# A change to a kernel

A Trainium2 kernel in raw Bass. Each change is traced through the code before it is run; then its result is given, and at the end why.

## The inputs

From the reference program:

~~~python
kernel_name = 'mk_gps_d1_gnn_r8_19b7ab'
~~~

The reference program's inputs, by name, type and shape:

~~~text
x: float32 [2500, 256]
src: int32 [42500]
dst: int32 [42500]
edge_attr_18: float32 [42500, 18]
edge_attr_256: float32 [42500, 256]
edge_attr_54: float32 [42500, 54]
L0_gnn_w_f1a: float32 [54, 64]
L0_gnn_w_f1b: float32 [64, 256]
L0_gnn_w_f2a: float32 [18, 64]
L0_gnn_w_f2b: float32 [64, 256]
L0_gnn_c1_wl: float32 [256, 256]
L0_gnn_c1_bl: float32 [256]
L0_gnn_c1_wr: float32 [256, 256]
L0_gnn_c2_wl: float32 [256, 256]
L0_gnn_c2_bl: float32 [256]
L0_gnn_c2_wr: float32 [256, 256]
L0_gnn_lin1_w: float32 [256, 256]
L0_gnn_lin1_b: float32 [256]
L0_gnn_lin2_w: float32 [256, 256]
L0_gnn_lin2_b: float32 [256]
L0_gnn_cat_w: float32 [512, 256]
L0_gnn_cat_b: float32 [256]
L0_gnn_gn_w: float32 [256]
L0_gnn_gn_b: float32 [256]
L0_gnn_gn_ms: float32 [256]
L0_mix_wq: float32 [256, 256]
L0_mix_bq: float32 [256]
L0_mix_wk: float32 [256, 256]
L0_mix_bk: float32 [256]
L0_mix_wv: float32 [256, 256]
L0_mix_bv: float32 [256]
L0_mix_wo: float32 [256, 256]
L0_mix_bo: float32 [256]
L0_ffn_W_gat: float32 [256, 16]
L0_ffn_att_src: float32 [4, 4]
L0_ffn_att_dst: float32 [4, 4]
L0_ffn_b_gat: float32 [16]
L0_ffn_ln_gamma: float32 [16]
L0_ffn_ln_beta: float32 [16]
L0_ffn_W1: float32 [4, 256, 512]
L0_ffn_b1: float32 [4, 512]
L0_ffn_W2: float32 [4, 512, 256]
L0_ffn_b2: float32 [4, 256]
L0_ffn_edge_index: int32 [2, 131072]
~~~

## The kernel

This version passes the check below. Parts that the changes do not touch are left out, as marked.

~~~python
from contextlib import ExitStack
import numpy as np
import concourse.bass as bass
from concourse import mybir
ALU = mybir.AluOpType
ACT = mybir.ActivationFunctionType
F32 = mybir.dt.float32
BF16 = mybir.dt.bfloat16
I32 = mybir.dt.int32
F22 = mybir.dt.float32r
AX = mybir.AxisListType.X
RMAX = bass.bass_isa.ReduceOp.max
P = 128
N = 2500
C = 256
NB = 125
T = N // NB
NW = 500
NC = N // NW
BW = NW // NB
E1 = 42500
CT = 7
CH = P * CT
NCH = 48
WIN = 64
NWIN = NCH
DEPTH = 3
KV = 4
FT = 4
IDX = 6
AHEAD = 2
MIXER = 8 * NC
FOLDS = 5
BY_POOL = 3
E2 = 131072
EC = E2 // P
HEADS, NEXP = 4, 4
HE = HEADS * NEXP
TS = HE + HEADS
TD = 2 * HEADS
G = 8
ROUNDS = 12
LEAD = 3
STEPS = NC * (NEXP - 1)
DW = 500
DH = N // DW
QUADS = (6, 5, 6, 5)
SAFE = 16.0
SORT_BLOCKS = (0, 5, 5, 5, 0)
SORTED = sum(SORT_BLOCKS)
EVEN = 72
TAIL = 8 * SORTED - EVEN
KCAP = EC + 4 * G
LOWER = 32
UPPER = -(-N // LOWER)
RCOLS = 4 * sum(QUADS)
CCOLS = RCOLS * ROUNDS
HID = 512
HM = HID // P
HALF = NW // 2
MAGIC = 12582912.0
EPS = 1e-5
class Steps:
    def __init__(self, eng, sem):
        self.eng, self.sem, self.base, self.k = eng, sem, 0, 0
    def did(self, ins):
        ins.then_inc(self.sem, 1)
        self.k += 1
    def settle(self):
        self.eng.wait_ge(self.sem, self.base + self.k)
    def then(self, ins):
        self.did(ins)
        self.settle()
    def restart(self, base):
        self.base, self.k = base, 0
def build(nc, x, src, dst, ea54, ea256, edges, wf1aT, wf1b, wlrT, lin, catw, vecs,
          wkv, bkv, wq, wo, wgat, atts, attd, bgat, lng, lnb,
          w1, b1, w2, b2, out):
    with ExitStack() as ctx:
        def sb(name, shape, dt=F32):
            return ctx.enter_context(nc.sbuf_tensor(name, shape, dt))
        def sem(name):
            return ctx.enter_context(nc.semaphore(name))
        psum = ctx.enter_context(nc.psum_tensor("psum", [P, 8, 512], F32))
        bank = [psum[:, i, :] for i in range(8)]
        xn_rows_d = nc.dram_tensor("xn_rows", [N, C], F32).ap()
        source_rows_d = nc.dram_tensor("source_rows", [N, TS], F32).ap()
        dest_rows_d = nc.dram_tensor("dest_rows", [N, TD], F32).ap()
        tails_d = nc.dram_tensor("tails", [2 * P, TAIL], F32).ap()
        counts_d = nc.dram_tensor("counts", [UPPER, LOWER], F32).ap()
        segment_maxima_d = nc.dram_tensor("segment_maxima", [N, HEADS], F32).ap()
# ... lines 92 to 96 left out
        both = sb("both_windows", [P, WIN])
# ... lines 98 to 107 left out
        NCOL = 14
# ... lines 109 to 126 left out
        srci = sb("srci", [P, IDX, CT], I32)
# ... lines 128 to 134 left out
        fraw = shared[:, 8 * P:8 * P + 2 * FT * P]
        feat = [fraw[:, FT * P * i:FT * P * i + FT * P].rearrange("p (t e) -> p t e", t=FT) for i in range(2)]
        parts = sb("parts", [P, 2 * CH], F22)
        wf = sb("filter_weights", [P, C])
        last_weights = sb("last_weights", [P, C])
        TU = 2 * DH * TS + DW
        values = [parts[:, TU * i:TU * i + 2 * DH * TS].rearrange("p (k d v) -> p k d v", k=2, d=DH) for i in range(2)]
        digit = [parts[:, TU * i + 2 * DH * TS:TU * i + TU] for i in range(2)]
        LOW = 20608
        low = sb("low", [P, LOW])
        HIGH = 13440
        high = sb("high", [P, HIGH])
        def cut(buf, off, *shape, dt=None):
            n = int(np.prod(shape))
            v = buf[:, off:off + n]
            if dt is not None:
                v = v.bitcast(dt)
                if dt == BF16:
                    shape = shape[:-1] + (shape[-1] * 2,)
            if len(shape) == 1:
                return v
            names = "abcd"[:len(shape)]
            return v.rearrange(f"p ({' '.join(names)}) -> p {' '.join(names)}",
                               **{c: s for c, s in zip(names[1:], shape[1:])})
        HTW = N + WIN
# ... lines 160 to 184 left out
        Y = cut(low, 0, T, NEXP, C)
# ... lines 186 to 193 left out
        gate = [m[:, :, C:2 * C] for m in msgs]
# ... lines 195 to 201 left out
        HT = cut(high, o, 2, N)
        rows2 = cut(high, o, T, C); o += T * C
        L = cut(high, o, 4, NW); o += 4 * NW
        KEYS = HIGH - EC
# ... lines 206 to 233 left out
        GATS = o
# ... lines 235 to 264 left out
        def col(i, mm):
            return cols[:, 2 * i + mm:2 * i + mm + 1]
# ... lines 267 to 303 left out
        normaliser_taken = sem("normaliser_taken")
        normaliser_inverted = sem("normaliser_inverted")
        attention_normalised = sem("attention_normalised")
        mix_taken = sem("mix_taken")
        destinations_loaded = sem("destinations_loaded")
        windows_measured = sem("windows_measured")
        reduced_over_partitions = sem("reduced_over_partitions")
        window_bases_ready = sem("window_bases_ready")
        gate_loaded = [sem(f"gate_loaded{i}") for i in range(DEPTH)]
        indices_loaded = [sem(f"indices_loaded{i}") for i in range(IDX)]
        features_loaded = [sem(f"features_loaded{i}") for i in range(2)]
        sources_gathered = [[sem(f"sources_gathered{i}_{h}") for h in range(2)] for i in range(DEPTH)]
        windows_selected = sem("windows_selected")
        filters_multiplied = sem("filters_multiplied")
        first_messages_ready = sem("first_messages_ready")
        sources_filtered = sem("sources_filtered")
        gates_squared = sem("gates_squared")
        messages_ready = sem("messages_ready")
        windows_moved = sem("windows_moved")
        messages_summed = sem("messages_summed")
        window_copied = sem("window_copied")
        window_transposed = sem("window_transposed")
# ... lines 326 to 391 left out
        ROWS = (slice(0, 112), slice(112, NB))
        def over(v, *shape):
            return v.unsqueeze(len(shape) - 1).broadcast_to(shape)
        @block.sync
        def _(sp):
# ... lines 397 to 404 left out
            sp.dma_start(cols[:, 0:2 * CMU], vecs).then_inc(weights_loaded[2], 16)
            sp.dma_start(high[:, 3 * CT * 2 * C + 2 * CT * WIN:][:, 0:6 * C].rearrange("p (w k n) -> p w k n", w=3, k=2),
                         wlrT[0:3].rearrange("w (k p) n -> p w k n", p=P)).then_inc(weights_loaded[2], 16)
            for k in range(2):
# ... lines 409 to 412 left out
            sp.dma_start(cat_s, catw.rearrange("(k p) n -> p k n", p=P)).then_inc(weights_loaded[3], 16)
            sp.dma_start(b1c[:, :], b1).then_inc(weights_loaded[3], 16)
            for g in range(NC):
                if g < BY_POOL:
                    sp.wait_ge(rows_normalised_by_pool, BW * (g + 1))
                else:
                    sp.wait_ge(rows_normalised, BW * (g + 1 - BY_POOL))
                for b in ROWS:
                    sp.dma_start(xn_v[b, BW * g:BW * g + BW, :], rows_n[b, BW * g:BW * g + BW, :]).then_inc(rows_stored, 16)
            for j in range(AHEAD):
                sp.dma_start(srci[:, j, :], src[j]).then_inc(indices_loaded[j], 16)
            sp.wait_ge(window_bases_ready, 1)
            npass = sp.value_load(celli[0:1, 0:1], min_val=1, max_val=N // WIN + 1)
            with sp.Fori(0, npass) as p:
                with sp.Fori(0, NCH // IDX) as i:
                    for j in range(IDX):
                        q = p * NCH + i * IDX + j
                        c = i * IDX + j
                        sp.wait_ge(filters_multiplied, q * 2 + 2)
                        ft = ea54[bass.ds(c, 1)].rearrange("o f t p -> (o f) t p")
                        for r, first, part in ((0, 0, slice(0, 2)), (64, 1, slice(1, 3))):
                            sp.dma_start(feat[j % 2][r:r + 54].rearrange("f (a b) p -> f a (b p)", b=2),
                                         ft[:, first:first + 6, :].rearrange("f (a b) p -> f a b p", b=3)[:, :, part, :]
                                         .rearrange("f a b p -> f a (b p)")).then_inc(features_loaded[j % 2], 16)
                        sp.wait_ge(messages_summed, q * 2 + 2)
                        a = (j + AHEAD) % IDX
                        sp.dma_start(srci[:, a, :], src[bass.ds(c + AHEAD, 1)].rearrange("o p t -> (o p) t")
                                     ).then_inc(indices_loaded[a], 16)
                        sp.dma_start(gate[j % DEPTH], ea256[bass.ds(c, 1)].rearrange("o p (t c) -> (o p) t c", t=CT)
                                     ).then_inc(gate_loaded[j % DEPTH], 16)
            sp.wait_ge(messages_summed, npass * (2 * NCH) + 2 * DEPTH)
            sp.dma_start(esrc, edges[0].rearrange("(p c) -> p c", p=P)).then_inc(second_edges_loaded, 16)
            sp.dma_start(edst, edges[1].rearrange("(p c) -> p c", p=P)).then_inc(second_edges_loaded, 16)
            for e in range(2):
                if e == 1:
                    sp.wait_ge(windows_measured, 3)
                sp.dma_start(W1s[e], w1[e].rearrange("(k p) n -> p k n", p=P)).then_inc(expert_weights_loaded[e], 16)
                sp.dma_start(W2s[e], w2[e].rearrange("(k p) n -> p k n", p=P)).then_inc(expert_weights_loaded[e], 16)
            sp.wait_ge(tails_sorted, 1)
            for i in range(2):
                sp.dma_start(tails_d[P * i:P * i + P, :], kbuf[:, EVEN:EVEN + TAIL]).then_inc(tails_stored, 16)
            sp.wait_ge(tails_stored, 32)
            skewed = bass.AP(tails_d.tensor, 0, [[TAIL, P], [2 * TAIL + 1, TAIL]])
            sp.dma_start(tail, skewed, allow_slow_non_contiguous=True).then_inc(tails_loaded, 16)
            sp.wait_ge(sum_by_feature_ready, NC)
            sp.dma_start(wg[:, :, 0:HE], wgat.rearrange("(k p) n -> p k n", p=P)).then_inc(gat_vectors_loaded, 16)
            sp.dma_start(attb[:, 0:HE], atts.partition_broadcast(P)).then_inc(gat_vectors_loaded, 16)
            sp.dma_start(attb[:, HE:2 * HE], attd.partition_broadcast(P)).then_inc(gat_vectors_loaded, 16)
            for i, v in enumerate((bgat, lng, lnb)):
                sp.dma_start(bgb[:, HE * i:HE * i + HE], v.partition_broadcast(P)).then_inc(gat_vectors_loaded, 16)
            sp.dma_start(b2b, b2.rearrange("e c -> (e c)").partition_broadcast(P)).then_inc(gat_vectors_loaded, 16)
# ... lines 464 to 467 left out
            wide = sp.value_load(celli[0:1, 3:4], min_val=0, max_val=1)
            with sp.If(wide):
                sp.dma_start(ssrc, edges[0].rearrange("(p c) -> p c", p=P)).then_inc(slow_edges_loaded, 16)
                sp.dma_start(sdst, edges[1].rearrange("(p c) -> p c", p=P)).then_inc(slow_edges_loaded, 16)
# ... lines 472 to 487 left out
            sp.dma_start(node_counts[0:NB], counts_d.rearrange("a b -> (a b)")[0:N].rearrange("(t p) -> p t", p=NB),
                         allow_slow_non_contiguous=True).then_inc(counts_loaded, 16)
            for g in range(NC):
                sp.wait_ge(rows_finished, g + 1)
# ... lines 492 to 495 left out
        def _(pool):
# ... lines 497 to 500 left out
            pool.iota(iota[:, :], pattern=[[1, DW]], base=0, channel_multiplier=0,
                      allow_small_or_imprecise_dtypes=True).then_inc(constants_made, 1)
            for g in range(BY_POOL):
                pool.wait_ge(scale_ready, g + 1)
# ... lines 505 to 507 left out
            pool.memset(low[:, T * C:4 * HTW], 0.0).then_inc(sums_region_cleared, 1)
            pool.wait_ge(windows_measured, 1)
            pool.partition_all_reduce(ared[:, :], small[:, :], P, RMAX).then_inc(reduced_over_partitions, 1)
            pool.wait_ge(rows_stored, 32 * NC)
            pool.wait_ge(window_bases_ready, 1)
            npass = pool.value_load(celli[0:1, 0:1], min_val=1, max_val=N // WIN + 1)
            with pool.Fori(0, npass) as p:
                with pool.Fori(0, NCH // IDX) as i:
                    for j in range(IDX):
                        pool.wait_ge(indices_loaded[j], (p * (NCH // IDX) + i) * 16 + 16)
                        for h, tiles in enumerate((range(0, 4), range(4, CT))):
                            pool.wait_ge(messages_summed, p * (2 * NCH) + i * (2 * IDX) + (2 * j + h + 1))
                            pool.sem_inc(waits_passed, 1)
                            for t in tiles:
                                pool.indirect_dma_start(
                                    gath[j % DEPTH][:, t, :], None, xn_rows_d,
                                    bass.IndirectOffsetOnAxis(ap=srci[:, j, t:t + 1], axis=0)
                                ).then_inc(sources_gathered[j % DEPTH][h], 16)
            pool.wait_ge(windows_measured, 2)
            pool.partition_all_reduce(ared[:, 0:1], small[:, 0:1], P, RMAX).then_inc(reduced_over_partitions, 1)
            pool.iota(digit_quads, pattern=[[1, UPPER], [0, 4]], base=0, channel_multiplier=0,
                      allow_small_or_imprecise_dtypes=True).then_inc(digits_ready, 1)
            pool.wait_ge(logits_reduced, 1)
            pool.partition_all_reduce(logit_ends_all[:, 0:9], logit_ends[:, 0:9], P, RMAX).then_inc(reduced_over_partitions, 1)
            pool.wait_ge(span_compared, 1)
            wide = pool.value_load(celli[0:1, 3:4], min_val=0, max_val=1)
            with pool.If(wide):
                pool.wait_ge(tables_stored, 32)
                with pool.Fori(0, EC) as c:
                    pool.wait_ge(slow_sources_ready, c + 1)
                    pool.sem_inc(waits_passed, 1)
                    pool.indirect_dma_start(srow, None, source_rows_d,
                                            bass.IndirectOffsetOnAxis(ap=sidx, axis=0)).then_inc(slow_sources_gathered, 16)
                pool.wait_ge(slow_maxima_by_partition, 1)
                pool.partition_all_reduce(max_reduced, max_table_flat, P, RMAX).then_inc(slow_maxima_reduced, 1)
# ... lines 543 to 545 left out
            def gathers(r, b):
                pool.wait_ge(round_indices_ready, r + 1)
                pool.sem_inc(waits_passed, 1)
                for t in range(G):
                    pool.indirect_dma_start(sources[b][:, t, :], None, source_rows_d,
                                            bass.IndirectOffsetOnAxis(ap=index[b][:, 0, t:t + 1], axis=0)).then_inc(round_gathered[b], 16)
                    pool.indirect_dma_start(dests[b][:, t, :], None, dest_rows_d,
                                            bass.IndirectOffsetOnAxis(ap=index[b][:, 1, t:t + 1], axis=0)).then_inc(round_gathered[b], 16)
            for r in range(ROUNDS):
                gathers(r, r % 2)
            with pool.Fori(0, rem) as r:
                gathers(r + ROUNDS, ROUNDS % 2)
            with pool.Fori(0, NC) as n:
                for h in range(2):
                    pool.wait_ge(last_expert_taken, n * 2 + (h + 1))
                    v = Y[0:NB, bass.ds(n * BW + 2 * h, 2), NEXP - 1, :]
                    pool.tensor_tensor(v, v, b2b[0:NB, C * (NEXP - 1):].unsqueeze(1).broadcast_to((NB, 2, C)),
                                       ALU.add).then_inc(last_expert_biased, 1)
        @block.tensor
        def _(pe):
            pe.wait_ge(constants_made, 1)
            def turn_rows(rows, g, used, banks):
                for k in range(2):
                    u = used + 2 * g + k
                    if 2 * g + k >= len(banks):
                        pe.wait_ge(transposes_copied, u - len(banks) + 1)
                    for b in range(BW):
                        ins = pe.transpose(banks[(2 * g + k) % len(banks)][:, NB * b:NB * b + NB],
                                           rows[0:NB, BW * g + b, P * k:P * k + P], ident[0:NB, 0:NB])
                    ins.then_inc(rows_transposed, 1)
            for g in range(NC):
# ... lines 577 to 581 left out
                if g == BY_POOL - 1:
                    pe.wait_ge(weights_loaded[1], 16 * 2)
                    pe.matmul(bank[4][0:54, 0:C], wf1[0:64, 0:54], wf1[0:64, 54:54 + C],
                              start=True, stop=True).then_inc(filter_folded, 1)
            pe.wait_ge(weights_loaded[0], 16 * 2)
            def kv_sum(t):
                pe.wait_ge(k_feature_ready, t + 1)
                for c in range(2):
                    ins = pe.matmul(bank[6 + c][:, 0:C], rows_n[0:NB, t, P * c:P * c + P], kexp[0:NB, t % KV, :],
                                    start=(t == 0), stop=(t == T - 1))
                ins.then_inc(kv_summed, 1)
# ... lines 593 to 618 left out
            def fold(p, w):
                if w:
                    pe.wait_ge(folds_copied, p * 4 + w)
                else:
                    pe.wait_ge(key_sums_taken, 2)
                    pe.wait_ge(mix_taken, p * (2 * NC) + 2)
                for mm in range(2):
                    for k in range(2):
                        ins = pe.matmul(bank[7][:, C * mm:C * mm + C], wlr[w][k][:, P * mm:P * mm + P],
                                        linw[:, w // 2, k, :], start=(k == 0), stop=(k == 1))
                ins.then_inc(folds_multiplied, 1)
            def fold_biases(p):
                pe.wait_ge(folds_copied, p * 4 + 4)
                for b in range(2):
                    for mm in range(2):
                        for k in range(2):
                            ins = pe.matmul(bank[7][:, 2 * b + mm:1 + 2 * b + mm], linw[:, b, k, P * mm:P * mm + P],
                                            col(CBL1 + b, k), start=(k == 0), stop=(k == 1))
                ins.then_inc(biases_multiplied, 1)
            def mixer(p, i):
# ... lines 639 to 648 left out
                elif k in (4, 6):
                    pe.wait_ge(attention_normalised, m * 2 + (k // 2 + 1))
                else:
                    pe.wait_ge(mix_taken, m * 2 + 3)
                if k < 2:
# ... lines 654 to 656 left out
                elif k < 6:
                    c = k // 2 - 1
                    ins = pe.matmul(bank[7][:, 0:NW], kvbd[:, c, 1 - k % 2, :], q_feature[c], start=True, stop=True)
                else:
                    mm = k - 6
                    for kk in range(2):
# ... lines 663 to 665 left out
            def job(p, c):
                if c < FOLDS - 1:
                    fold(p, c)
                elif c == FOLDS - 1:
                    fold_biases(p)
                elif c < FOLDS + MIXER:
                    mixer(p, c - FOLDS)
            pe.wait_ge(constants_made, 3)
            pe.wait_ge(window_bases_ready, 1)
            npass = pe.value_load(celli[0:1, 0:1], min_val=1, max_val=N // WIN + 1)
            def filters(q, use, j, h):
                if h == 0:
                    pe.wait_ge(features_loaded[j % 2], use * 32 + 32)
                pe.wait_ge(messages_ready, q * 2 + (h + 1))
                for t, r, slot in (((0, 0, 0), (2, 64, 0), (1, 0, 1), (3, 64, 1)),
                                   ((4, 0, 3), (5, 64, 2), (6, 64, 3)))[h]:
                    s = t + h
                    ins = pe.matmul(bank[2 + s // 2][:, C * (s % 2):C * (s % 2) + C],
                                    feat[j % 2][r:r + 54, slot, :], wf[r:r + 54, :], start=True, stop=True)
                ins.then_inc(filters_multiplied, 1)
            def sums(q, j, h):
                if h == 0:
                    pe.wait_ge(window_copied, q + 1)
                    pe.wait_ge(windows_selected, q + 1)
                pe.wait_ge(messages_ready, q * 2 + (h + 3))
                for t in (range(0, 4), range(4, CT))[h]:
                    g = slice(WIN * (t % 2), WIN * (t % 2) + WIN)
                    ins = pe.matmul(bank[j % 2][g, :], sel[j % 2][:, t, :], msgs[j % DEPTH][:, t, :],
                                    start=(t < 2), stop=(t >= CT - 2), skip_group_check=True)
                ins.then_inc(messages_summed, 1)
            def turn_window(v, w):
                pe.wait_ge(window_copied, v + 3)
                pe.wait_ge(window_added, v + 2)
                for f in range(4):
                    ins = pe.matmul(bank[6][:, WIN * f:WIN * f + WIN], wsum[w % 2][:, P * f:P * f + P], both[:, :],
                                    start=True, stop=True)
                ins.then_inc(window_transposed, 1)
            with pe.Fori(0, npass) as p:
                for h in range(2):
                    filters(p * NCH, p * (NCH // 2), 0, h)
                for c in range(NCH):
                    for h in range(2):
                        if c + 1 < NCH:
                            filters(p * NCH + (c + 1), p * (NCH // 2) + (c + 1) // 2, c + 1, h)
                        sums(p * NCH + c, c, h)
                    if c:
                        turn_window(p * NWIN + (c - 1), c - 1)
                    job(p, c)
                turn_window(p * NWIN + (NCH - 1), NCH - 1)
            with pe.Fori(0, NC) as n:
                for u in range(4):
                    pe.wait_ge(dense_biased, n * 4 + (u + 1))
                    for k in range(2):
                        pe.matmul(bank[u][:, 0:NW], folded[:, u - u % 2 + 1, k, P * (u % 2):P * (u % 2) + P],
                                  xT[:, k, bass.ds(n * NW, NW)], start=(k == 0), stop=False)
                pe.wait_ge(window_added, npass * NWIN + 2)
                pe.sem_inc(waits_passed, 1)
                for u in range(4):
                    for k in range(2):
                        ins = pe.matmul(bank[u][:, 0:NW], folded[:, u - u % 2, k, P * (u % 2):P * (u % 2) + P],
                                        hT[:, u - u % 2 + k, bass.ds(n * NW, NW)], start=False, stop=(k == 1))
                    ins.then_inc(dense_multiplied, 1)
                pe.wait_ge(cat_taken, n * 2 + 2)
# ... lines 729 to 735 left out
            def turn_back(g):
                pe.wait_ge(sum_by_feature_ready, g + 1)
                for t in range(BW * g, BW * g + BW):
                    if t >= 4:
                        pe.wait_ge(sum_rows_ready, t - 3)
                    for k in range(2):
                        ins = pe.transpose(bank[t % 4][0:NB, P * k:P * k + P], mixT[:, k, NB * t:NB * t + NB],
                                           ident[:, :])
                    ins.then_inc(sum_transposed, 1)
            def table(g):
                pe.wait_ge(transposes_copied, 2 * NC + 2 * g + 2)
                for t in range(BW * g, BW * g + BW):
                    for k in range(2):
                        ins = pe.matmul(bank[4][0:NB, 24 * t:24 * t + 24], xT[:, k, NB * t:NB * t + NB], wg[:, k, :],
                                        start=(k == 0), stop=(k == 1))
                return ins
# ... lines 752 to 769 left out
            def tile_sums(r, i):
                pe.wait_ge(outer_ready, r * G + (i + 1))
                for k in range(2):
                    ins = pe.matmul(bank[6][0:DH * TS, 0:DW], values[i % 2][:, k].rearrange("p d v -> p (d v)"),
                                    digit[i % 2], start=False, stop=True, skip_group_check=True)
                ins.then_inc(outer_summed, 1)
            def quarter(r, k):
                pe.wait_ge(counts_ready, r * 4 + (k + 1))
                for t in range(QUADS[k]):
                    ins = pe.matmul(bank[7][:, 0:4 * UPPER], lower_hot[k % 2][:, t].rearrange("p a s -> p (a s)"),
                                    upper_hot[k % 2][:, t].rearrange("p a s -> p (a s)"),
                                    start=False, stop=True, skip_group_check=True)
                ins.then_inc(counts_summed, 1)
                tile_sums(r, 2 * k)
                tile_sums(r, 2 * k + 1)
            def hidden(e, n, r, part):
                for mm in part:
                    pe.wait_ge(hidden_ready, r * HM + (mm + 1))
                    for k in range(2):
                        ins = pe.matmul(bank[mm][:, 0:NW], W1s[e % 2][:, k, P * mm:P * mm + P],
                                        xT[:, k, bass.ds(n * NW, NW)], start=(k == 0), stop=(k == 1))
                    ins.then_inc(hidden_multiplied, 1)
            def results(e, r, part):
                for k in part:
                    pe.wait_ge(hidden_ready, r * HM + (k + 5))
                    for b in range(BW):
                        ins = pe.matmul(bank[4 + b // 2][0:NB, C * (b % 2):C * (b % 2) + C], hid[:, k, NB * b:NB * b + NB],
                                        W2s[e % 2][:, k, :], start=(k == 0 and b % 2 == 0), stop=(k == HM - 1),
                                        skip_group_check=True)
                    if k == HM - 1:
                        ins.then_inc(expert_multiplied, 1)
            def step(e, n, with_round=True):
                r = n + e * NC
                hidden(e, n, r, (0, 1))
# ... lines 804 to 849 left out
        def _(act):
# ... lines 851 to 868 left out
            def deviation(k, g):
                b = slice(BW * g, BW * g + BW)
                act.wait_ge(stats_ready, NC * k + g + 1)
                act.activation(sd[0:NB, b], mv[0:NB, b, 1], ACT.Sqrt, bias=epsc[0:NB, :]).then_inc(deviation_ready, 1)
            def turned(g, used, banks):
                for k in range(2):
                    act.wait_ge(rows_transposed, used + 2 * g + k + 1)
                    act.copy(xT[:, k, NW * g:NW * g + NW],
                             banks[(2 * g + k) % len(banks)][:, 0:NW]).then_inc(transposes_copied, 1)
# ... lines 878 to 886 left out
            act.wait_ge(filter_folded, 1)
            act.copy(wf[0:54, :], bank[4][0:54, 0:C])
            act.copy(wf[64:118, :], bank[4][0:54, 0:C]).then_inc(filter_copied, 1)
            turned(3, 0, bank[0:4])
            turned(4, 0, bank[0:4])
# ... lines 892 to 895 left out
            def copy_fold(p, w):
                act.wait_ge(folds_multiplied, p * 4 + (w + 1))
                act.copy(folded[:, w, :, :].rearrange("p a b -> p (a b)"), bank[7]).then_inc(folds_copied, 1)
# ... lines 899 to 902 left out
            def mixer(p, i):
# ... lines 904 to 911 left out
                elif k < 6:
                    act.wait_ge(mix_taken, m * 2 + 2)
                    act.activation(att[:, k // 2 - 1, :], bank[7][:, 0:NW], ACT.Identity,
                                   bias=tinyc[:, :]).then_inc(normaliser_taken, 1)
                else:
                    act.activation(mixT[:, k - 6, NW * n:NW * n + NW], bank[7][:, 0:NW], ACT.Identity,
                                   bias=col(CBO, k - 6)).then_inc(mix_taken, 1)
            act.wait_ge(window_bases_ready, 1)
            npass = act.value_load(celli[0:1, 0:1], min_val=1, max_val=N // WIN + 1)
            def select(p, c, j):
                q = p * NCH + c
                act.wait_ge(messages_summed, q * 2 + 4)
                for t in range(CT):
                    ins = act.activation(sel[j][:, t, :], iota[:, 0:WIN], ACT.Abs,
                                         bias=nrel[:, bass.ds(c, 1), t:t + 1].rearrange("p o t -> p (o t)"))
                ins.then_inc(scalar_steps, 1)
                act.wait_ge(scalar_steps, q + 1)
                act.activation(sel[j], sel[j], ACT.Relu, bias=onec[:, :], scale=-1.0).then_inc(windows_selected, 1)
            def square(p, c, h):
                ts = (slice(0, 4), slice(4, CT))[h]
                act.wait_ge(first_messages_ready, (p * NCH + c) * 2 + (h + 1))
                act.activation(gate[c % DEPTH][:, ts, :], gate[c % DEPTH][:, ts, :], ACT.Square).then_inc(gates_squared, 1)
            def copy_window(p, w, b):
                act.wait_ge(messages_summed, p * (2 * NCH) + 2 * (w + 1 + DEPTH))
                act.wait_ge(window_transposed, p * NWIN + (w + 1))
                act.copy(wsum[b], bank[b]).then_inc(window_copied, 1)
            with act.Fori(0, npass) as p:
                act.wait_ge(windows_moved, p + 1)
                select(p, 0, 0)
# ... lines 941 to 943 left out
                for c in range(NCH):
# ... lines 945 to 953 left out
                    if c + 2 < NCH:
                        select(p, c + 2, c % 2)
            act.wait_ge(messages_summed, npass * (2 * NCH) + 2 * DEPTH)
            with act.Fori(0, NC) as n:
                act.wait_ge(cat_multiplied, n * 2 + 2)
                for u in range(4):
# ... lines 960 to 962 left out
                for mm in range(2):
                    act.wait_ge(cat_multiplied, n * 2 + (mm + 3))
                    act.activation(HT[:, mm, bass.ds(n * NW, NW)], bank[4 + mm][:, 0:NW], ACT.Identity,
                                   bias=col(CCAT, mm)).then_inc(cat_taken, 1)
            act.wait_ge(graphnorm_steps, 1)
# ... lines 968 to 980 left out
            def exponents(r):
                act.wait_ge(logits_ready, r + 1)
                act.activation(weighted[:, :, HE:TS], edge_logit, ACT.Exp).then_inc(exponents_ready, 1)
            def gelus(e, r):
                act.wait_ge(expert_multiplied, r + 1)
                for mm in range(HM):
                    act.wait_ge(hidden_multiplied, r * HM + (mm + 1))
                    act.activation(hid[:, mm, :], bank[mm][:, 0:NW],
                                   ACT.Gelu, bias=b1c[:, e * HM + mm:e * HM + mm + 1]).then_inc(hidden_ready, 1)
# ... lines 990 to 997 left out
            def last_gelus(n):
                gelus(NEXP - 1, STEPS + n)
            def last_results(n):
                act.wait_ge(expert_multiplied, STEPS + n + 2)
                for h in range(2):
                    act.copy(Y[0:NB, n * BW + 2 * h:n * BW + 2 * h + 2, NEXP - 1, :],
                             bank[4 + h][0:NB, :].rearrange("p (b c) -> p b c", b=2)).then_inc(last_expert_taken, 1)
# ... lines 1005 to 1025 left out
        def _(dve):
# ... lines 1027 to 1036 left out
            dve.wait_ge(constants_made, 2)
            TT(both[:, :], ident[:, 0:WIN], ident[:, WIN:2 * WIN], ALU.add).then_inc(constants_made, 1)
            def measure_windows():
                dve.wait_ge(destinations_loaded, 16)
                st.then(dve.tensor_copy(nrel[:, :, :], nrel[:, :, :].bitcast(I32)))
                st.did(dve.tensor_reduce(small[:, 0:NWIN], nrel_w, AX, ALU.min))
                dve.tensor_reduce(small[:, NWIN:2 * NWIN], nrel_w, AX, ALU.max)
                st.settle()
                dve.tensor_scalar(small[:, 0:NWIN], small[:, 0:NWIN], -1.0, None, ALU.mult).then_inc(windows_measured, 1)
            def measure(rows, g):
                for t in range(BW * g, BW * g + BW):
                    st.did(dve.bn_stats(stats[0:NB, t, :], rows[0:NB, t, :]))
                st.settle()
                for t in range(BW * g, BW * g + BW):
                    ins = dve.bn_aggr(mv[0:NB, t, :], stats[0:NB, t, :])
                ins.then_inc(stats_ready, 1)
            def scale(k, g):
                b = slice(BW * g, BW * g + BW)
                dve.wait_ge(deviation_ready, NC * k + g + 1)
                dve.reciprocal(rs[0:NB, b], sd[0:NB, b]).then_inc(scale_ready, 1)
            def normalise(rows, out_rows, k, g):
                scale(k, g)
                dve.wait_ge(scale_ready, NC * k + g + 1)
                for t in range(BW * g, BW * g + BW):
                    TS1(out_rows[0:NB, t, :], rows[0:NB, t, :], mv[0:NB, t, 0:1], rs[0:NB, t:t + 1],
                        ALU.subtract, ALU.mult).then_inc(rows_normalised, 1)
# ... lines 1063 to 1072 left out
            def place_windows():
                dve.wait_ge(reduced_over_partitions, 1)
                st.did(TT(nrel_w, nrel_w, over(ared[:, 0:NWIN], P, NWIN, CT), ALU.add))
                st.then(TT(small[:, 0:NWIN], ared[:, NWIN:2 * NWIN], ared[:, 0:NWIN], ALU.add))
                st.then(dve.tensor_reduce(cellf[:, 0:1], small[:, 0:NWIN], AX, ALU.max))
                st.then(dve.tensor_copy(celli[:, 0:1], cellf[:, 0:1]))
                st.then(TS1(celli[:, 1:2], celli[:, 0:1], WIN.bit_length() - 1, None, ALU.arith_shift_right))
                st.did(TS1(celli[:, 0:1], celli[:, 1:2], 1.0, None, ALU.add))
                st.did(TS1(nrel[:, :, :], nrel[:, :, :], -1.0, None, ALU.mult))
                st.did(TS1(basef[:, :], ared[0:1, 0:NWIN], -1.0, None, ALU.mult))
                st.settle()
                dve.tensor_copy(basei[:, :], basef[:, :]).then_inc(window_bases_ready, 1)
            dve.wait_ge(weights_loaded[0], 16 * 2)
            def key_map(t):
                dve.wait_ge(k_exponent, t + 1)
                STT(kexp[0:NB, t % KV, :], kexp[0:NB, t % KV, :], 1.0, kraw[0:NB, t % KV, :],
                    ALU.min, ALU.add).then_inc(k_feature_ready, 1)
                dve.wait_ge(k_feature_ready, t + 1)
                if t:
                    dve.wait_ge(keys_summed, t)
                    TT(key_sum[0:NB, :], key_sum[0:NB, :], kexp[0:NB, t % KV, :], ALU.add).then_inc(keys_summed, 1)
                else:
                    dve.tensor_copy(key_sum[0:NB, :], kexp[0:NB, 0, :]).then_inc(keys_summed, 1)
# ... lines 1096 to 1125 left out
            def take_biases(p):
                dve.wait_ge(biases_multiplied, p + 1)
                TT(fbias[:, :], bank[7][:, 0:4], cols[:, 2 * CLB1:2 * CLB1 + 4], ALU.add).then_inc(biases_folded, 1)
# ... lines 1129 to 1139 left out
                    c = k // 2 - 1
                    dve.wait_ge(normaliser_inverted, m * 2 + (c + 1))
                    dve.wait_ge(mixer_multiplied, p * MIXER + (i + 1))
                    TT(att[:, c, :], bank[7][:, 0:NW], att[:, c, :], ALU.mult).then_inc(attention_normalised, 1)
            def second_half(i):
                c = i % 8 // 2 - 1
                dve.reciprocal(att[:, c, HALF:NW], att[:, c, HALF:NW]).then_inc(normaliser_inverted, 1)
            npass = dve.value_load(celli[0:1, 0:1], min_val=1, max_val=N // WIN + 1)
            v0 = st.base + st.k
            halves = (slice(0, 4), slice(4, CT))
            banks = (psum[:, 2:4, :].rearrange("p b (t c) -> p (b t) c", c=C),
                     psum[:, 4:6, :].rearrange("p b (t c) -> p (b t) c", c=C)[:, 1:CT - 3, :])
            def chunk(p, c, use, j):
                d, q = j % DEPTH, p * NCH + c
                def filtered(h):
                    dve.wait_ge(sources_gathered[d][h], use * (16 * (4, CT - 4)[h]))
                    dve.wait_ge(filters_multiplied, q * 2 + (h + 5))
                    TT(banks[h], banks[h], gath[d][:, halves[h], :], ALU.mult).then_inc(sources_filtered, 1)
                def first(h):
                    dve.wait_ge(sources_filtered, q * 2 + (h + 1))
                    TT(gath[d][:, halves[h], :], banks[h], gate[d][:, halves[h], :], ALU.mult).then_inc(first_messages_ready, 1)
                def second(h):
                    dve.wait_ge(gates_squared, q * 2 + (h + 1))
                    TT(gate[d][:, halves[h], :], banks[h], gate[d][:, halves[h], :], ALU.mult).then_inc(messages_ready, 1)
                dve.wait_ge(gate_loaded[d], use * 16)
                filtered(0)
                first(0)
                filtered(1)
                if FOLDS + 2 <= c < FOLDS + MIXER + 2 and (c - FOLDS - 2) % 8 in (2, 4):
                    second_half(c - FOLDS - 2)
                second(0)
                first(1)
                if c > 1:
                    add_window(p, c - 2, c - 2)
                second(1)
            def add_window(p, c, w):
                v = p * NWIN + c
                dve.wait_ge(window_transposed, v + 3)
                dve.wait_ge(window_added, v + 2)
                dve.sem_inc(waits_passed, 1)
                at = dve.value_load(basei[0:1, bass.ds(c, 1)], min_val=0, max_val=N)
                TT(hT[:, :, bass.ds(at, WIN)], hT[:, :, bass.ds(at, WIN)],
                   bank[6][:, 0:4 * WIN].rearrange("p (f w) -> p f w", f=4), ALU.add).then_inc(window_added, 1)
            U3 = NCH // DEPTH
            with dve.Fori(0, npass) as p:
                for c in range(NCH):
                    chunk(p, c, p * U3 + (c // DEPTH + 1), c)
                    if c == FOLDS:
                        take_biases(p)
# ... lines 1189 to 1192 left out
                st.restart(v0 + p * 2)
                st.did(TS1(nrel[:, :, :], nrel[:, :, :], float(WIN), None, ALU.add))
                st.then(TS1(basef[:, :], basef[:, :], float(WIN), float(N), ALU.add, ALU.min))
                st.settle()
# ... lines 1197 to 1199 left out
            def sort_step(st, s):
                st.did(dve.max(srt[:, :], ekey))
                st.settle()
                dve.sem_inc(waits_passed, 1)
                st.did(dve.match_replace(ekey, srt[:, :], ekey, 0.0))
                st.then(dve.tensor_copy(kbuf[:, bass.ds(s * 8, 8)], srt[:, :]))
                dve.sem_inc(waits_passed, 1)
            def leaky(n):
                for u in range(4):
                    dve.wait_ge(dense_biased, n * 4 + (u + 5))
                    STT(L[:, u, :], L[:, u, :], 0.1, L[:, u, :], ALU.mult, ALU.max).then_inc(dense_leaky, 1)
            def measure_features(n):
                dve.wait_ge(cat_taken, n * 2 + 4)
                for mm in range(2):
                    st.did(dve.bn_stats(gstat[:, mm, bass.ds(n, 1), :].rearrange("p o s -> p (o s)"),
                                        HT[:, mm, bass.ds(n * NW, NW)]))
# ... lines 1216 to 1220 left out
            A, B = cnt_a[:, 0:EC], cnt_b[:, 0:EC]
# ... lines 1222 to 1383 left out
            def prepare(r, b):
                index_b, digits_b = index[b], digits[b]
                st.then(TS1(key_int, kbuf[:, bass.ds(r * G, G)], -1.0, None, ALU.add))
                st.did(TS1(index_b[:, 0], key_int, 4095, None, ALU.bitwise_and))
                st.then(TS1(dest_int, key_int, 12, None, ALU.arith_shift_right))
                st.did(TS1(index_b[:, 0], index_b[:, 0], float(N - 1), None, ALU.min))
                st.did(TS1(digits_b[:, 0], dest_int, 0.5, 1.0 / DW, ALU.add, ALU.mult))
                st.then(TS1(index_b[:, 1], dest_int, 0.0, None, ALU.max))
                st.then(TS1(digits_b[:, 0], digits_b[:, 0], -0.5, MAGIC, ALU.add, ALU.add))
                st.then(TS1(digits_b[:, 0], digits_b[:, 0], -MAGIC, None, ALU.add))
                STT(digits_b[:, 1], digits_b[:, 0], -float(DW), dest_int, ALU.mult, ALU.add).then_inc(round_indices_ready, 1)
            def logits(r, b, use):
                dve.wait_ge(round_gathered[b], use * (32 * G))
                st.then(TT(edge_logit, sources[b][:, :, HE:TS], dests[b][:, :, 0:4], ALU.add))
                st.then(STT(edge_logit, edge_logit, 0.2, edge_logit, ALU.mult, ALU.max))
                TT(edge_logit, edge_logit, dests[b][:, :, 4:8], ALU.subtract).then_inc(logits_ready, 1)
            def weigh(r, b, following, first=False):
                dve.wait_ge(round_indices_ready, r + 1)
                if not first:
# ... lines 1403 to 1413 left out
            def tile(r, i):
                dve.wait_ge(outer_summed, r * G + (i + 1))
                TS1(digit[i % 2], iota[:, :], lower_digit[:, i:i + 1], None, ALU.is_equal)
                TT(values[i % 2], upper_digit_hot[:, i:i + 1, :].unsqueeze(3).broadcast_to((P, 2, DH, TS)),
                   weighted_parts[:, i, :, :].unsqueeze(2).broadcast_to((P, 2, DH, TS)), ALU.mult).then_inc(outer_ready, 1)
            def quarter(r, k):
                dve.wait_ge(counts_summed, r * 4 + (k + 1))
                q = QUADS[k]
                for buf, of, d in ((upper_hot[k % 2], cnt_upper, UPPER), (lower_hot[k % 2], cnt_lower, LOWER)):
                    quads = of[:, bass.ds(r * RCOLS + 4 * sum(QUADS[:k]), 4 * q)].rearrange("p (q s) -> p q s", s=4)
                    ins = TT(buf[:, 0:q], quads.unsqueeze(2).broadcast_to((P, q, d, 4)),
                             digit_quads[:, 0:d, :].unsqueeze(1).broadcast_to((P, q, d, 4)), ALU.is_equal)
                ins.then_inc(counts_ready, 1)
                tile(r, 2 * k)
                tile(r, 2 * k + 1)
            prepare(0, 0)
            prepare(1, 1)
            R = slice(0, NB)
            per_round = 15
            def take(e, n):
                r = n + e * NC
                dve.wait_ge(expert_multiplied, r + 2)
                TT(Y[0:NB, bass.ds(n * BW, BW), e, :], psum[0:NB, 4:6, :].rearrange("p b (t c) -> p (b t) c", c=C),
                   b2b[0:NB, C * e:C * e + C].unsqueeze(1).broadcast_to((NB, BW, C)), ALU.add).then_inc(expert_taken, 1)
# ... lines 1438 to 1491 left out
            def by_value(i):
                return bgb[R, HE * i:HE * i + HE].unsqueeze(1).broadcast_to((NB, T, HE))
# ... lines 1494 to 1536 left out
def kernel(**a):
# ... lines 1538 to 1540 left out
    EP = NCH * CH
    def pad(v, fill):
        return np.concatenate([v, np.full((EP - E1,) + v.shape[1:], fill, v.dtype)])
    src = pad(a["src"], 0).reshape(NCH, P, CT)
    src = np.concatenate([src, src[:AHEAD]])
# ... lines 1546 to 1569 left out
    aps = {k[3:]: nc.dram_tensor(k, v.shape, mybir.dt.from_np(v.dtype), kind="ExternalInput").ap()
           for k, v in arrays.items()}
    out = nc.dram_tensor("out_rows", (N, C), F32, kind="ExternalOutput").ap()
# ... lines 1573 to 1576 left out
~~~

## The check

Each version is built for the chip and then run in the instruction-level simulator with its race detector on. The run must end, and the outputs must be finite and agree with the reference within bounds. A version can fail by a data race, a semaphore race, a deadlock, NaN or inf, wrong values, a read of memory that it has not written, or a refusal by the build. The simulator fills memory that was never written with NaN and refuses most reads of bytes that still belong to an earlier tile.

## Change 1, to the kernel above

~~~diff
--- before.py
+++ after.py
@@ -27,8 +27,11 @@
 DEPTH = 3
 KV = 4
 FT = 4
-IDX = 6
+IDX3 = 3
+IDX = 2 * IDX3
 AHEAD = 2
+TILES = (range(0, CT, 2), range(1, CT, 2))
+HALVES = (slice(0, CT, 2), slice(1, CT, 2))
 MIXER = 8 * NC
 FOLDS = 5
 BY_POOL = 3
@@ -310,7 +313,7 @@
         reduced_over_partitions = sem("reduced_over_partitions")
         window_bases_ready = sem("window_bases_ready")
         gate_loaded = [sem(f"gate_loaded{i}") for i in range(DEPTH)]
-        indices_loaded = [sem(f"indices_loaded{i}") for i in range(IDX)]
+        indices_loaded = [sem(f"indices_loaded{i}") for i in range(2)]
         features_loaded = [sem(f"features_loaded{i}") for i in range(2)]
         sources_gathered = [[sem(f"sources_gathered{i}_{h}") for h in range(2)] for i in range(DEPTH)]
         windows_selected = sem("windows_selected")
@@ -419,27 +422,28 @@
                     sp.wait_ge(rows_normalised, BW * (g + 1 - BY_POOL))
                 for b in ROWS:
                     sp.dma_start(xn_v[b, BW * g:BW * g + BW, :], rows_n[b, BW * g:BW * g + BW, :]).then_inc(rows_stored, 16)
-            for j in range(AHEAD):
-                sp.dma_start(srci[:, j, :], src[j]).then_inc(indices_loaded[j], 16)
+            def indices(g):
+                sp.dma_start(srci[:, IDX3 * (g % 2):IDX3 * (g % 2) + IDX3, :],
+                             src[IDX3 * g:IDX3 * g + IDX3].rearrange("c p t -> p c t")).then_inc(indices_loaded[g % 2], 16)
+            indices(0)
             sp.wait_ge(window_bases_ready, 1)
             npass = sp.value_load(celli[0:1, 0:1], min_val=1, max_val=N // WIN + 1)
             with sp.Fori(0, npass) as p:
-                with sp.Fori(0, NCH // IDX) as i:
-                    for j in range(IDX):
-                        q = p * NCH + i * IDX + j
-                        c = i * IDX + j
-                        sp.wait_ge(filters_multiplied, q * 2 + 2)
-                        ft = ea54[bass.ds(c, 1)].rearrange("o f t p -> (o f) t p")
-                        for r, first, part in ((0, 0, slice(0, 2)), (64, 1, slice(1, 3))):
-                            sp.dma_start(feat[j % 2][r:r + 54].rearrange("f (a b) p -> f a (b p)", b=2),
-                                         ft[:, first:first + 6, :].rearrange("f (a b) p -> f a b p", b=3)[:, :, part, :]
-                                         .rearrange("f a b p -> f a (b p)")).then_inc(features_loaded[j % 2], 16)
-                        sp.wait_ge(messages_summed, q * 2 + 2)
-                        a = (j + AHEAD) % IDX
-                        sp.dma_start(srci[:, a, :], src[bass.ds(c + AHEAD, 1)].rearrange("o p t -> (o p) t")
-                                     ).then_inc(indices_loaded[a], 16)
-                        sp.dma_start(gate[j % DEPTH], ea256[bass.ds(c, 1)].rearrange("o p (t c) -> (o p) t c", t=CT)
-                                     ).then_inc(gate_loaded[j % DEPTH], 16)
+                for c in range(NCH):
+                    sp.wait_ge(filters_multiplied, p * (2 * NCH) + (2 * c + 2))
+                    if c < NCH - 2:
+                        sp.dma_start(fraw[:, FT * P * (c % 2):FT * P * (c % 2) + FT * P],
+                                     bass.AP(ea54.tensor, 54 * CT * P * c, [[3 * P, 2], [CT * P, 64], [1, FT * P]])
+                                     ).then_inc(features_loaded[c % 2], 16)
+                    else:
+                        for r in range(2):
+                            sp.dma_start(feat[c % 2][64 * r:64 * r + 54], ea54[c][:, 3 * r:3 * r + FT, :]
+                                         ).then_inc(features_loaded[c % 2], 16)
+                    sp.wait_ge(messages_summed, p * (2 * NCH) + (2 * c + 2))
+                    if c % IDX3 == IDX3 - 1:
+                        indices((c // IDX3 + 1) % (NCH // IDX3))
+                    sp.dma_start(gate[c % DEPTH], ea256[c].rearrange("p (t c) -> p t c", t=CT)
+                                 ).then_inc(gate_loaded[c % DEPTH], 16)
             sp.wait_ge(messages_summed, npass * (2 * NCH) + 2 * DEPTH)
             sp.dma_start(esrc, edges[0].rearrange("(p c) -> p c", p=P)).then_inc(second_edges_loaded, 16)
             sp.dma_start(edst, edges[1].rearrange("(p c) -> p c", p=P)).then_inc(second_edges_loaded, 16)
@@ -514,8 +518,9 @@
             with pool.Fori(0, npass) as p:
                 with pool.Fori(0, NCH // IDX) as i:
                     for j in range(IDX):
-                        pool.wait_ge(indices_loaded[j], (p * (NCH // IDX) + i) * 16 + 16)
-                        for h, tiles in enumerate((range(0, 4), range(4, CT))):
+                        if j % IDX3 == 0:
+                            pool.wait_ge(indices_loaded[j // IDX3], (p * (NCH // IDX) + i) * 16 + 16)
+                        for h, tiles in enumerate(TILES):
                             pool.wait_ge(messages_summed, p * (2 * NCH) + i * (2 * IDX) + (2 * j + h + 1))
                             pool.sem_inc(waits_passed, 1)
                             for t in tiles:
@@ -673,25 +678,25 @@
             pe.wait_ge(constants_made, 3)
             pe.wait_ge(window_bases_ready, 1)
             npass = pe.value_load(celli[0:1, 0:1], min_val=1, max_val=N // WIN + 1)
-            def filters(q, use, j, h):
+            def filters(p, c, h):
                 if h == 0:
-                    pe.wait_ge(features_loaded[j % 2], use * 32 + 32)
-                pe.wait_ge(messages_ready, q * 2 + (h + 1))
-                for t, r, slot in (((0, 0, 0), (2, 64, 0), (1, 0, 1), (3, 64, 1)),
-                                   ((4, 0, 3), (5, 64, 2), (6, 64, 3)))[h]:
-                    s = t + h
+                    pe.wait_ge(features_loaded[c % 2], p * (8 * NCH + 16) + (c // 2 * 16 + (16 if c < NCH - 2 else 32)))
+                pe.wait_ge(messages_ready, p * (2 * NCH) + (2 * c + h + 1))
+                for t, r in (((0, 0), (4, 64), (2, 0), (6, 64)),
+                             ((1, 0), (5, 64), (3, 0)))[h]:
+                    s = (t // 2, t // 2 + 5)[h]
                     ins = pe.matmul(bank[2 + s // 2][:, C * (s % 2):C * (s % 2) + C],
-                                    feat[j % 2][r:r + 54, slot, :], wf[r:r + 54, :], start=True, stop=True)
+                                    feat[c % 2][r:r + 54, t if r == 0 else t - 3, :], wf[r:r + 54, :], start=True, stop=True)
                 ins.then_inc(filters_multiplied, 1)
             def sums(q, j, h):
                 if h == 0:
                     pe.wait_ge(window_copied, q + 1)
                     pe.wait_ge(windows_selected, q + 1)
                 pe.wait_ge(messages_ready, q * 2 + (h + 3))
-                for t in (range(0, 4), range(4, CT))[h]:
-                    g = slice(WIN * (t % 2), WIN * (t % 2) + WIN)
+                for i, t in enumerate(TILES[h]):
+                    g = slice(WIN * (i % 2), WIN * (i % 2) + WIN)
                     ins = pe.matmul(bank[j % 2][g, :], sel[j % 2][:, t, :], msgs[j % DEPTH][:, t, :],
-                                    start=(t < 2), stop=(t >= CT - 2), skip_group_check=True)
+                                    start=(h == 0 and i < 2), stop=(h == 1 and i >= 1), skip_group_check=True)
                 ins.then_inc(messages_summed, 1)
             def turn_window(v, w):
                 pe.wait_ge(window_copied, v + 3)
@@ -702,11 +707,11 @@
                 ins.then_inc(window_transposed, 1)
             with pe.Fori(0, npass) as p:
                 for h in range(2):
-                    filters(p * NCH, p * (NCH // 2), 0, h)
+                    filters(p, 0, h)
                 for c in range(NCH):
                     for h in range(2):
                         if c + 1 < NCH:
-                            filters(p * NCH + (c + 1), p * (NCH // 2) + (c + 1) // 2, c + 1, h)
+                            filters(p, c + 1, h)
                         sums(p * NCH + c, c, h)
                     if c:
                         turn_window(p * NWIN + (c - 1), c - 1)
@@ -928,7 +933,7 @@
                 act.wait_ge(scalar_steps, q + 1)
                 act.activation(sel[j], sel[j], ACT.Relu, bias=onec[:, :], scale=-1.0).then_inc(windows_selected, 1)
             def square(p, c, h):
-                ts = (slice(0, 4), slice(4, CT))[h]
+                ts = HALVES[h]
                 act.wait_ge(first_messages_ready, (p * NCH + c) * 2 + (h + 1))
                 act.activation(gate[c % DEPTH][:, ts, :], gate[c % DEPTH][:, ts, :], ACT.Square).then_inc(gates_squared, 1)
             def copy_window(p, w, b):
@@ -1146,7 +1151,7 @@
                 dve.reciprocal(att[:, c, HALF:NW], att[:, c, HALF:NW]).then_inc(normaliser_inverted, 1)
             npass = dve.value_load(celli[0:1, 0:1], min_val=1, max_val=N // WIN + 1)
             v0 = st.base + st.k
-            halves = (slice(0, 4), slice(4, CT))
+            halves = HALVES
             banks = (psum[:, 2:4, :].rearrange("p b (t c) -> p (b t) c", c=C),
                      psum[:, 4:6, :].rearrange("p b (t c) -> p (b t) c", c=C)[:, 1:CT - 3, :])
             def chunk(p, c, use, j):
~~~

### Trace

1. The diff, in order.
   - Constants: `IDX3 = 3`, `IDX = 6` as before. `TILES` and `HALVES` split seven tiles into even (0,2,4,6) and odd (1,3,5).
   - Semaphores: `indices_loaded` shrinks from six to two.
   - SP: `indices(g)` loads three chunks into `srci`. The chunk loop is unrolled. Features come as one 128-partition DMA for c < 46, and as two 54-row DMAs for c = 46, 47.
   - Pool: it waits once per three chunks and gathers by `TILES`.
   - PE `filters`: new waits, row groups, slots and banks 2 to 5.
   - PE `sums`: it walks `TILES[h]`, with new start and stop flags in banks 0 and 1.
   - ACT `square` and DVE `halves`: strided slices of `gate` and `gath`.

2. Index slots. The wait `messages_summed >= 2c+2` takes its base from the final wait, `npass * 96 + 6`, so the count is 6 + 2 × chunks summed.
   - Before the loop, `indices(0)` fills slots 0..2.
   - At c=2 (value 6), `indices(1)` fills slots 3..5, unused in the first pass.
   - At c=5 (value 12, chunks 0..2 summed), `indices(2)` refills slots 0..2, whose gathers have ended.
   - At c=47 (value 96, chunks up to 44 summed), `indices(0)` overwrites group 14, chunks 42..44.
   No slot is overwritten while a gather may read it.

3. Index semaphores. Group 0 gives `indices_loaded[0]` 16, and group 2 gives it 32. Pool waits 16 at i=0 and 32 at i=1. At pass 1, i=0 it waits 144: eight even groups plus the reload at c=47. Odd groups count likewise. Could two loads on one semaphore be in flight together? Group 2 is issued only after chunks 0..2 are summed, which needed group 0 whole, so no. Chunk 3 needs only the load at c=2, and chunk 6 the one at c=5 after chunk 2 is summed, so no cycle forms.

4. The feature source. The base is 54·7·128·c, with steps 384 by 2, 896 by 64 and 1 by 512. Partition 64h+f receives row f, tiles 3h..3h+3. Since 384+512 = 896, each run ends with its row. Rows 54..63 come from chunk c+1. At c=45 the last row is 2430+63 = 2493, below 2592. At c=47 it would be 2601, and the else branch avoids that. Partitions 54..63 and 118..127 are never matmul operands.

5. Operand form. The destination is [128,512] and the source [2,64,512]: 65536 elements each, in the same order, with the destination's partitions in dim 0. Would the builder refuse unequal ranks? The Trainium skill does not say, and no printed line decides it. It stays a small build risk. The alias map of `shared` is left out, so the extra partitions cannot be checked further.

6. Feature counts. Each buffer has 24 chunks a pass: 23 × 16 + 32 = 400, and `8 * NCH + 16` is 400. Chunk 0 waits 16, chunk 20 waits 176, and chunk 46 waits 23·16+32 = 400. SP's wait `filters_multiplied >= 2c+2`, with base 4 by the DVE wait `q*2+h+5`, means chunk c-2's filters are done, so each load finds the buffer free and the previous one landed. This closes.

7. Gathers and messages. Half 0 has four gathers and half 1 three, matching the DVE waits of 64 and 48 per use. Pool's wait 2q+h+1 means half h of chunk q-3 is summed, and `sums` reads exactly `TILES[h]` there. `square`, `first` and `second` use the same `HALVES`, so each half keeps disjoint tiles. Gate loading still waits for both halves.

8. `sums` flags. Half 0 visits column groups 0, 64, 0, 64, starting at i=0 and 1. Half 1 visits 0, 64, 0, stopping at i=1 (group 64) and i=2 (group 0). Each start clears only its own quadrants. `both` adds the groups later, so which tile goes to which group does not matter.

9. `filters`, values. In half 0, tile 0 goes to s0, 4 to s2, 2 to s1, 6 to s3. `banks[0]` then reads s0..s3 as tiles 0,2,4,6. In half 1, tile 1 goes to s5, 5 to s7, 3 to s6, and `banks[1]` reads s5..s7 as tiles 1,3,5. Slots: at r=0 slot t, at r=64 slot t-3, so tile 4 is slot 1, 5 slot 2 and 6 slot 3. The numbers are right.

10. `filters`, banks by row tile. Operands at `r:r + 54` with r = 0 and r = 64 occupy different row tiles. Do two of them write one bank?
   - Half 0: bank 2 takes tiles 0 and 2, both r=0; bank 3 takes 4 and 6, both r=64. Clean.
   - Half 1: `((1, 0), (5, 64), (3, 0))`. Tile 1: s=5, bank 4, columns 256..511, r=0. Tile 5: s=7, bank 5, columns 256..511, r=64. Tile 3: s=6, bank 5, columns 0..255, r=0.
   Bank 5 is therefore written from row tile 64 and then from row tile 0, on all 128 output partitions.

11. Is anything between those two matmuls? The loop body holds only `ins = pe.matmul(...)`, and the increment follows the last. By the Trainium skill on the tensor engine, matmuls in distinct row groups run concurrently, starting a few ns apart. The skill's PSUM page says two TensorE writes from different row tiles of one tiling mode into one bank × quadrant collide, disjoint addresses included, and that software must order them. Ordered completion does not separate the streams.

12. Did the old code have this pair? Its half 1 was tile 4 (r=0, bank 4), 5 (r=64, bank 5) and 6 (r=64, bank 5). Bank 5 had one row tile, so the conflict is new. It arises first for chunk 0 in `filters(p, 0, 1)` and recurs on every chunk.

13. Neighbouring pairs. Tile 6 (r=64, bank 3) then tile 1 (r=0, bank 4) differ in bank, and so do tiles 1 and 5. The 128-row `sums` use banks 0 and 1. Only tiles 5 and 3 collide.

14. Weighing. Index groups, feature counts, gathers, column groups and numeric mapping all close. The unequal ranks in the feature DMA leave a small risk of refusal. The firm fault is bank 5 written by row tiles 64 and 0 with no wait between, on every schedule. The forecast is a PSUM bank conflict reported as a data race; a pass would need the check not to model row-tile collisions.

Verdict before the run: it fails with a data race (chance of passing: 19 in 100).

### Result

The version failed with a data race.

~~~text
PsumBankConflict: PSUM bank conflict (core 0): PE WRITE(psum) and the earlier PE WRITE(psum) both use PSUM bank 5, partitions 0-31, and nothing orders them: the earlier instruction is PE instruction #133 and engine PE is only synchronized with PE instructions through #121. PSUM collision: two Tensor Engine matmuls from different row tiles (stationary operands at SBUF partitions 64 and 0, tiling mode 64x128) write the same PSUM bank quadrant (partitions 0-127 and 0-127) without ordering. The PE array runs different row tiles of one tiling mode concurrently; on trn2 this is NRT error 1004 (PSUM_COLLISION) at 4 or more fp32 columns per matmul and silently wrong sums at 1-2 columns.
Prior Instruction I-1721 :  PE Matmult out=[dt.float32@psum_set+2816:[[4096, 128], [1, 256]]] in=[dt.float32@filter_weights_set+16384:[[256, 54], [1, 256]], dt.float32@shared_set+204032:[[3168, 54], [1, 128]]] start_tensor_calc=True stop_tensor_calc=True tile_size=(64, 128) tile_position=(64, 0) 
Current Instruction I-1722 :  PE Matmult out=[dt.float32@psum_set+2560:[[4096, 128], [1, 256]]] in=[dt.float32@filter_weights_set:[[256, 54], [1, 256]], dt.float32@shared_set+1408:[[3168, 54], [1, 128]]] start_tensor_calc=True stop_tensor_calc=True tile_size=(64, 128) tile_position=(0, 0)  update:S[filters_multiplied]++1
~~~

## Trying a fix

Steps 10 and 11 found this fault: I-1721 is tile 5 at tile_position (64, 0), I-1722 tile 3 at (0, 0), both in bank 5. The repair needs one row tile there; the loads already put tile 3 at r=64, slot 0, too.

~~~diff
--- before.py
+++ after.py
@@ -684,5 +684,5 @@
                 pe.wait_ge(messages_ready, p * (2 * NCH) + (2 * c + h + 1))
                 for t, r in (((0, 0), (4, 64), (2, 0), (6, 64)),
-                             ((1, 0), (5, 64), (3, 0)))[h]:
+                             ((1, 0), (5, 64), (3, 64)))[h]:
                     s = (t // 2, t // 2 + 5)[h]
                     ins = pe.matmul(bank[2 + s // 2][:, C * (s % 2):C * (s % 2) + C],
~~~

Bank 5 now takes tiles 5 and 3 from row tile 64 only; bank 4 keeps tile 1 from row tile 0. The slot expression gives 3 - 3 = 0, which both feature loads fill with tile 3, so the values and column places stay as they were. Counts do not change. The remaining risk is a fault hidden behind the first, above all other users of partitions 54 to 63 and 118 to 127 of `shared`, whose lines are left out. A pass is likely. Chance of passing: 88 in 100.

The patched version passed the check.

The run confirms that tiles 5 and 3 may share bank 5 once both are read from partition 64, and that the rest of the run brings no second fault in the check; the patched version was not run on a chip. The patch cures the fault. It adds no wait and gives up no part of the change, since the new feature loads already place tile 3 in the upper half.

## Why change 1 failed

The deciding rule is in the message and on the Trainium skill's PSUM page: two matmuls from different row tiles of one tiling mode may not write one bank and quadrant unordered, disjoint columns included. A chip would be harmed too: at 256 columns per matmul both sources give error 1004.

The trace in hindsight. The cause was reached rightly: step 10 decided it, and steps 11 and 12 hold.

One slip, without effect: step 4 says "each run ends with its row". That holds for h = 1 (384 + 512 = 896); the h = 0 run ends at 512 of 896. The counts 400, 176 and 144 and the rows 2493 and 2601 recount correctly.

The doubt of step 5 about unequal ranks is settled for the build: the failing version reached the simulator, and the patched version keeps that DMA and passed. The alias map of `shared` is left out, so the trace could not judge the extra partitions; the passing run shows only that the check does not object.

To carry over. When a change reorders row-tiled matmuls or moves their operands to another start partition or their outputs to another bank, list for each the PSUM bank, the output quadrants and the operands' start partition, and check that no bank and quadrant is written from two row tiles of one tiling mode without a wait or an explicit drain between, even at disjoint columns.
